# A change to a kernel

A Trainium2 kernel in raw Bass. Each change is traced through the code before it is run; then its result is given, and at the end why.

## The inputs

From the reference program:

~~~python
kernel_name = 'mk_adj_resnorm_d4_adj_r2_b6daa0'
~~~

The reference program's inputs, by name, type and shape:

~~~text
x: float32 [32, 256, 384]
adj: bool [32, 256, 256]
L0_gnn_W: float32 [12, 384, 32]
L0_gnn_b: float32 [32]
L0_gnn_w_src: float32 [12, 32, 1]
L0_gnn_w_dst: float32 [12, 32, 1]
L0_gnn_H_w: float32 [384, 384]
L0_gnn_H_b: float32 [384]
L1_gnn_Wq: float32 [384, 384]
L1_gnn_bq: float32 [384]
L1_gnn_Wk: float32 [384, 384]
L1_gnn_bk: float32 [384]
L1_gnn_Wv: float32 [384, 384]
L1_gnn_bv: float32 [384]
L1_gnn_Wf: float32 [384, 384]
L1_gnn_bf: float32 [384]
L2_gnn_Wq: float32 [384, 384]
L2_gnn_bq: float32 [384]
L2_gnn_Wk: float32 [384, 384]
L2_gnn_bk: float32 [384]
L2_gnn_Wv: float32 [384, 384]
L2_gnn_bv: float32 [384]
L2_gnn_Wf: float32 [384, 384]
L2_gnn_bf: float32 [384]
L3_gnn_Wq: float32 [384, 384]
L3_gnn_bq: float32 [384]
L3_gnn_Wk: float32 [384, 384]
L3_gnn_bk: float32 [384]
L3_gnn_Wv: float32 [384, 384]
L3_gnn_bv: float32 [384]
L3_gnn_Wf: float32 [384, 384]
L3_gnn_bf: float32 [384]
~~~

## The kernel

This version passes the check below. Parts that the changes do not touch are left out, as marked.

~~~python
import concourse.bass as bass
from concourse import mybir
from contextlib import ExitStack
F32 = mybir.dt.float32
F32R = mybir.dt.float32r
BF16 = mybir.dt.bfloat16
U8 = mybir.dt.uint8
ALU = mybir.AluOpType
ACT = mybir.ActivationFunctionType
P = 128
B, N, D = 32, 256, 384
NT = N // P
DC = D // P
# ... lines 14 to 16 left out
GAT_HEADS, GAT_DIM = 12, 32
HEADS, HEAD_DIM = 6, 64
# ... lines 19 to 23 left out
def at(per_unit, half, u, n):
    return half * (2 * per_unit) + (u * per_unit + n + START)
def start(eng, *sems):
    for s in sems:
        eng.sem_inc(s, START)
def f32(ap):
    return ap.bitcast(F32)
def every_slot(eng, first, slot):
    last = first + (HALVES - 1)
    slot(None, (first, 0), None)
    slot((first, 0), (first, 1), None)
    with eng.Fori(0, (HALVES - 1) // UNROLLED) as i:
        for pair in range(UNROLLED):
            half = first + i * UNROLLED + pair
# ... lines 38 to 41 left out
def behind(cur, prev, heads, j, lag):
    unit, h = (cur, j - lag) if j >= lag else (prev, j - lag + heads)
    return (*unit, h) if unit else None
# ... lines 45 to 51 left out
def gat_phase(nc, x, adj, y, w, w_sd, b_row, hb_rows, ident_dram, sel_dram, fold_dram, att_w, att_w_stage, att_w_loaded):
    STEPS = 9
    GROUPS = GAT_HEADS // 2
    with ExitStack() as ctx:
        def sb(name, shape, dt=F32):
            return ctx.enter_context(nc.sbuf_tensor("g_" + name, shape, dt))
        def sem(name):
            return ctx.enter_context(nc.semaphore("g_" + name))
        x_sb = [sb(f"x{p}", [P, NT, D]) for p in range(2)]
        adj_sb = [sb(f"adj{p}", [P, NT, N], U8) for p in range(2)]
        mask = [sb(f"mask{p}", [P, NT, N], BF16) for p in range(2)]
# ... lines 63 to 74 left out
        sel_src = sb("sel_src", [P, GAT_HEADS, N], F32R)
        half_neg = sb("half_neg", [P, NT])
        xt_hi, xt_lo = sb("xt_hi", [P, DC, N], F32R), sb("xt_lo", [P, DC, N], F32R)
        th = sb("th", [P, NT, D])
        tt_hi, tt_lo = sb("tt_hi", [P, DC, N], F32R), sb("tt_lo", [P, DC, N], F32R)
        sd = [sb(f"sd{p}", [P, N], F32R) for p in range(2)]
        h_split = [sb(f"h_split{p}", [P, NT, GAT_HEADS, P], F32R) for p in range(2)]
        gate = [sb(f"gate{p}", [P, NT, D]) for p in range(2)]
        v_sb = sb("v", [P, 3, NT, N])
        exps = sb("exps", [P, 4, NT, N])
# ... lines 85 to 87 left out
        pt_hi, pt_lo = sb("pt_hi", [P, 3, NT, N], F32R), sb("pt_lo", [P, 3, NT, N], F32R)
        ct = [sb(f"ct{p}", [P, GROUPS, N]) for p in range(2)]
# ... lines 90 to 98 left out
        z_ps = [ctx.enter_context(nc.psum_tensor(f"g_z{i}", [P, NT, N], F32)) for i in range(2)]
        pt_ps = [ctx.enter_context(nc.psum_tensor(f"g_pt{i}", [P, NT, N], F32)) for i in range(2)]
        cx_ps = [ctx.enter_context(nc.psum_tensor(f"g_cx{i}", [P, 512], F32)) for i in range(2)]
# ... lines 102 to 108 left out
        mask_ready, x_share, x_used = sem("mask_ready"), sem("x_share"), sem("x_used")
        pj_made = sem("pj_made")
        pj_hi = sem("pj_hi")
        hi_copied = sem("hi_copied")
        pj_read = sem("pj_read")
        back_made, back_read = sem("back_made"), sem("back_read")
        scores, lrelu, maxed = sem("scores"), sem("lrelu"), sem("maxed")
        exped, inverted = sem("exped"), sem("inverted")
        transposed, pt_hi_done, pt_split = sem("transposed"), sem("pt_hi_done"), sem("pt_split")
        contexts, ctx_read, ctx_bias, ctx_min, ctx_exp, elu_done = (
            sem("contexts"), sem("ctx_read"), sem("ctx_bias"), sem("ctx_min"), sem("ctx_exp"), sem("elu_done"))
        gate_done = sem("gate_done")
        gated, summed, bn, aggr = sem("gated"), sem("summed"), sem("bn"), sem("aggr")
        var_eps, rstd_done, ln_done = sem("var_eps"), sem("rstd_done"), sem("ln_done")
        X, H, TT, G, SD, LAST = 0, 2, 4, 6, 7, 8
# ... lines 124 to 132 left out
        T_LAG, C_LAG = 2, 4
# ... lines 134 to 137 left out
        def pj_bank(k):
            return pj_ps[BANK[k]]
# ... lines 140 to 142 left out
        def _(sp):
# ... lines 144 to 147 left out
            def store(half, u):
                held(sp, ln_done, at(NT, half, u, NT), passed)
# ... lines 150 to 174 left out
        def _(pool):
            start(pool, mask_ready, x_share, x_used, ctx_bias, summed, rstd_done, var_eps, ln_done)
# ... lines 177 to 179 left out
            def make_mask(half, u, prev):
# ... lines 181 to 183 left out
                pool.tensor_scalar(mask[u][:, :, :], adj_sb[u][:, :, :], -1.0, -MASKED_GAT, ALU.add, ALU.mult).then_inc(mask_ready, 1)
            def inverse_std(half, u, eps):
                held(pool, aggr, at(NT, half, u, NT), passed)
                pool.tensor_scalar(var[:, :], mv[:, :, 1], eps, None, ALU.add).then_inc(var_eps, 1)
                pool.wait_ge(var_eps, at(1, half, u, 1))
                pool.tensor_tensor(rstd[:, :], var[:, :], half_neg[:, :], ALU.pow).then_inc(rstd_done, 1)
            def add_bias(half, u):
                for t in range(NT):
                    pool.wait_ge(back_read, at(NT, half, u, t + 1))
                    last = pool.tensor_tensor(cx[:, t, :], cx[:, t, :], b_sb[:, :], ALU.add)
                last.then_inc(ctx_bias, 1)
            def total(half, u):
                held(pool, gated, at(1, half, u, 1), passed)
                pool.tensor_tensor(mix[:, :, :], mix[:, :, :], residual[u][:, :, :], ALU.add).then_inc(summed, 1)
            def share_of_x(half, u):
                pool.wait_ge(summed, at(1, half, u, -1))
                held(pool, gate_done, at(NT, half, u, NT), passed)
                pool.tensor_scalar(residual[u][:, :, :], gate[u][:, :, :], -1.0, 3.0, ALU.mult, ALU.add).then_inc(x_share, 1)
                pool.wait_ge(x_share, at(1, half, u, 1))
                pool.tensor_tensor(residual[u][:, :, :], residual[u][:, :, :], x_sb[u][:, :, :], ALU.mult).then_inc(x_used, 1)
            def layer_norm(half, u):
                pool.wait_ge(stored[u], half * 16 + START)
                held(pool, rstd_done, at(1, half, u, 1), passed)
                for t in range(NT):
                    pool.tensor_scalar(out_sb[u][:, t, :], mix[:, t, :], mv[:, t, 0:1], rstd[:, t:t + 1], ALU.subtract, ALU.mult).then_inc(ln_done, 1)
# ... lines 209 to 228 left out
        def _(act):
            start(act, pj_hi, lrelu, exped, pt_hi_done, ctx_read, ctx_exp, gate_done)
            act.wait_ge(consts_loaded, 7 * 16)
            for m in range(2):
                act.activation(w_hi[:, m], w_stage[:, m], ACT.Identity).then_inc(w_hi_done, 1)
            act.activation(sd_hi[:, :, :], sd_stage[:, :, :], ACT.Identity).then_inc(w_hi_done, 1)
            act.activation(hb_hi[:, :], hb_stage[:, :], ACT.Identity).then_inc(w_hi_done, 1)
            act.wait_ge(w_hi_done, 4)
            act.activation(hb[0:32, :], hb_hi[0:32, :], ACT.Identity)
            act.activation(ones[:, :], hb_stage[:, 0:P], ACT.Identity, scale=0.0, bias=1.0).then_inc(hb_ready, 1)
            act.wait_ge(zeros_ready, 2)
            def hi_of_step(half, u, k, prev):
                ps = pj_bank(k)
                act.wait_ge(pj_made, step(half, u, k) + 1)
                if k == SD:
                    act.activation(sd[u][:, :], ps[:, 0:N], ACT.Identity).then_inc(pj_hi, 1)
# ... lines 245 to 247 left out
                src = ps[:, 0:D].rearrange("p (c b e) -> p c b e", b=2, e=GAT_DIM)
                if prev:
                    act.wait_ge(contexts, at(GAT_HEADS, *prev, GAT_HEADS))
                for b, (hi, _) in enumerate(parts(u, t)):
                    last = act.activation(hi, src[:, :, b, :], ACT.Identity)
                last.then_inc(pj_hi, 1)
            def gate_tanh(half, u, k):
# ... lines 255 to 258 left out
                act.activation(gate[u][:, t, :], pj_bank(k)[:, 0:D], ACT.Tanh, scale=0.5).then_inc(gate_done, 1)
            def slot(cur, nxt, prev):
                for j in range(GAT_HEADS):
                    if cur:
                        act.wait_ge(scores, at(GAT_HEADS, *cur, j + 1))
                        act.wait_ge(exped, at(GAT_HEADS, *cur, j - 2))
                        act.activation(v_sb[:, j % 3], z_ps[j % 2][:, :, :], ACT.Relu, scale=-0.8).then_inc(lrelu, 1)
                    if head := behind(cur, prev, GAT_HEADS, j, 1):
                        half, u, h = head
                        act.wait_ge(maxed, at(GAT_HEADS, half, u, h + 1))
                        act.wait_ge(transposed, at(GAT_HEADS, half, u, h - 3))
                        for t in range(NT):
                            last = act.activation(exps[:, h % 4, t, :], v_sb[:, h % 3, t, :], ACT.Exp, scale=-1.0,
                                                  bias=nmax[:, u, h, t:t + 1], accum_out=sums[:, u, h, t:t + 1])
                        last.then_inc(exped, 1)
                    if nxt and PLAN.get(j) in HI_STEPS:
                        hi_of_step(*nxt, PLAN[j], prev)
                    if head := behind(cur, prev, GAT_HEADS, j, T_LAG):
                        half, u, h = head
                        act.wait_ge(transposed, at(GAT_HEADS, half, u, h + 1))
                        act.wait_ge(contexts, at(GAT_HEADS, half, u, h - 2))
                        act.activation(pt_hi[:, h % 3], pt_ps[h % 2][:, :, :], ACT.Identity).then_inc(pt_hi_done, 1)
                    head = behind(cur, prev, GAT_HEADS, j, C_LAG)
                    if head and head[2] % 2 == 1:
                        half, u, h = head
                        c = h // 2
                        act.wait_ge(contexts, at(GAT_HEADS, half, u, h + 1))
                        act.activation(ct[u][:, c, :], cx_ps[c % 2][:, 0:N], ACT.Identity).then_inc(ctx_read, 1)
# ... lines 287 to 293 left out
        def _(dve):
            start(dve, pj_read, hi_copied, back_read, maxed, inverted, pt_split, ctx_min, elu_done, gated, bn, aggr)
# ... lines 296 to 298 left out
            dve.tensor_copy(sel_src[:, :, :], sel[:, 1, :].unsqueeze(2).to_broadcast([P, GAT_HEADS, N])).then_inc(consts_ready, 1)
            for m in range(2):
                dve.wait_ge(w_hi_done, m + 1)
                dve.tensor_tensor(w_lo[:, m], w_stage[:, m], f32(w_hi[:, m]), ALU.subtract).then_inc(w_split, 1)
            dve.wait_ge(w_hi_done, 3)
            dve.tensor_tensor(sd_lo[:, :, :], sd_stage[:, :, :], f32(sd_hi[:, :, :]), ALU.subtract).then_inc(w_split, 1)
            dve.wait_ge(w_hi_done, 4)
            dve.tensor_tensor(hb[32:64, :], hb_stage[32:64, :], f32(hb_hi[32:64, :]), ALU.subtract).then_inc(w_split, 1)
            def lo_of_step(half, u, k):
                ps = pj_bank(k)
                if k in COPY_STEPS:
                    hi, lo, first = (xt_hi, xt_lo, X) if k < H else (tt_hi, tt_lo, TT)
                    cols = slice((k - first) * P, (k - first + 1) * P)
                    src = ps[:, 0:D].rearrange("p (c n) -> p c n", c=DC)
                    dve.wait_ge(pj_made, step(half, u, k) + 1)
                    dve.tensor_copy(hi[:, :, cols], src).then_inc(hi_copied, 1)
                    dve.wait_ge(hi_copied, at(len(COPY_STEPS), half, u, COPY_STEPS[k]))
                    dve.tensor_tensor(lo[:, :, cols], src, f32(hi[:, :, cols]), ALU.subtract).then_inc(pj_read, 1)
                    return
                dve.wait_ge(pj_hi, at(len(HI_STEPS), half, u, HI_STEPS[k]))
                if k in (H, H + 1):
                    src = ps[:, 0:D].rearrange("p (c b e) -> p c b e", b=2, e=GAT_DIM)
                    for b, (hi, lo) in enumerate(parts(u, k - H)):
                        last = dve.tensor_tensor(lo, src[:, :, b, :], f32(hi), ALU.subtract)
                    last.then_inc(pj_read, 1)
                elif k == SD:
                    for q in (1, 3):
                        rows = slice(32 * q, 32 * q + 32)
                        last = dve.tensor_tensor(sd[u][rows, :], ps[rows, 0:N], f32(sd[u][rows, :]), ALU.subtract)
                    last.then_inc(pj_read, 1)
            def invert(half, u):
                dve.wait_ge(exped, at(GAT_HEADS, half, u, GAT_HEADS))
                dve.reciprocal(recs[:, u, :, :], sums[:, u, :, :]).then_inc(inverted, 1)
            def divide(half, u, t):
                dve.wait_ge(inverted, at(1, half, u, 1))
                dve.wait_ge(back_made, at(NT, half, u, t + 1))
                dve.tensor_tensor(cx[:, t, :].rearrange("p (h e) -> p h e", e=GAT_DIM),
                                  back_bank[:, 0:D].rearrange("p (h e) -> p h e", e=GAT_DIM),
                                  recs[:, u, :, t].unsqueeze(2).to_broadcast([P, GAT_HEADS, GAT_DIM]), ALU.mult).then_inc(back_read, 1)
# ... lines 338 to 340 left out
            def elu_and_gate(half, u):
                dve.wait_ge(ctx_exp, at(1, half, u, 1))
                dve.scalar_tensor_tensor(cx[:, :, :], ce[:, :, :], -1.0, cx[:, :, :], ALU.add, ALU.max).then_inc(elu_done, 1)
                dve.wait_ge(elu_done, at(1, half, u, 1))
                dve.wait_ge(ln_done, at(NT, half, u, 0))
                dve.scalar_tensor_tensor(mix[:, :, :], gate[u][:, :, :], 1.0, cx[:, :, :], ALU.add, ALU.mult).then_inc(gated, 1)
            def statistics(half, u):
                dve.wait_ge(summed, at(1, half, u, 1))
                for t in range(NT):
                    dve.bn_stats(stats[:, t, :], mix[:, t, :]).then_inc(bn, 1)
                for t in range(NT):
                    held(dve, bn, at(NT, half, u, t + 1), passed)
                    dve.bn_aggr(mv[:, t, :], stats[:, t, :]).then_inc(aggr, 1)
            def slot(cur, nxt, prev):
                for j in range(GAT_HEADS):
                    if cur:
                        held(dve, lrelu, at(GAT_HEADS, *cur, j + 1), passed)
                        for t in range(NT):
                            last = dve.tensor_tensor_reduce(
                                out=v_sb[:, j % 3, t, :], in0=z_ps[j % 2][:, t, :], in1=v_sb[:, j % 3, t, :], scale=-1.0,
                                scalar=BIG, op0=ALU.add, op1=ALU.min, accum_out=nmax[:, cur[1], j, t:t + 1])
                        last.then_inc(maxed, 1)
# ... lines 363 to 368 left out
                    if head := behind(cur, prev, GAT_HEADS, j, T_LAG):
                        half, u, h = head
                        dve.wait_ge(pt_hi_done, at(GAT_HEADS, half, u, h + 1))
                        dve.tensor_tensor(pt_lo[:, h % 3], pt_ps[h % 2][:, :, :], f32(pt_hi[:, h % 3]), ALU.subtract).then_inc(pt_split, 1)
# ... lines 373 to 380 left out
        def _(pe):
            start(pe, pj_made, back_made, scores, transposed, contexts)
            def make_step(half, u, k, chunks):
                ps = pj_bank(k)
                if chunks[0] == 0:
                    if k == X:
                        pe.wait_ge(pj_read, reads(half, u, SD) - len(READ_STEPS))
                    elif k == TT:
                        pe.wait_ge(back_read, at(NT, half, u, -NT))
                        pe.wait_ge(pj_hi, at(len(HI_STEPS), half, u, HI_STEPS[H + 1]))
                    elif k in (X + 1, LAST):
                        pe.wait_ge(gate_done, at(NT, half, u, 0 if k == X + 1 else 1))
                    else:
                        pe.wait_ge(pj_read, reads(half, u, {H: X, H + 1: H, TT + 1: H + 1, G: TT, SD: TT + 1}[k]))
# ... lines 395 to 399 left out
                elif k in (H, H + 1, G, LAST):
                    m = 0 if k in (H, H + 1) else 1
                    t = 0 if k in (H, G) else 1
                    rows = slice(t * P, (t + 1) * P)
                    for c in chunks:
                        last = product(pe, ps[:, 0:D], (xt_hi[:, c, rows], xt_lo[:, c, rows]), (w_hi[:, m, c, :], w_lo[:, m, c, :]),
# ... lines 406 to 412 left out
                else:
                    for c in chunks:
                        last = product(pe, ps[:, 0:N], (sd_hi[:, c, :], sd_lo[:, c, :]), (tt_hi[:, c, :], tt_lo[:, c, :]),
# ... lines 416 to 418 left out
            def make_back(half, u, t, cur, nxt):
                if t == 0:
                    pe.wait_ge(ctx_read, at(GROUPS, half, u, GROUPS))
                    if nxt:
                        pe.wait_ge(pj_read, reads(*nxt, X + 1))
                    else:
                        pe.wait_ge(gate_done, at(NT, *(cur or (half, u)), NT))
                else:
                    pe.wait_ge(back_read, at(NT, half, u, t))
                for c in range(GROUPS):
                    last = pe.matmul(back_bank[:, c * 2 * GAT_DIM:(c + 1) * 2 * GAT_DIM], ct[u][:, c, t * P:(t + 1) * P], fold[:, :], start=True, stop=True)
                last.then_inc(back_made, 1)
            def slot(cur, nxt, prev):
                for j in range(GAT_HEADS):
                    if cur:
                        half, u = cur
                        if j == 0:
                            pe.wait_ge(pj_read, reads(half, u, SD))
                            pe.wait_ge(mask_ready, at(1, half, u, 1))
                        pe.wait_ge(maxed, at(GAT_HEADS, half, u, j - 1))
# ... lines 439 to 446 left out
                    if head := behind(cur, prev, GAT_HEADS, j, T_LAG):
                        half, u, h = head
                        pe.wait_ge(exped, at(GAT_HEADS, half, u, h + 1))
                        pe.wait_ge(pt_split, at(GAT_HEADS, half, u, h - 1))
                        for t in range(NT):
                            for kt in range(NT):
                                last = pe.transpose(pt_ps[h % 2][:, kt, t * P:(t + 1) * P], exps[:, h % 4, t, kt * P:(kt + 1) * P], ident[:, :])
                        last.then_inc(transposed, 1)
                    if head := behind(cur, prev, GAT_HEADS, j, C_LAG):
                        half, u, h = head
                        c = h // 2
                        pe.wait_ge(pt_split, at(GAT_HEADS, half, u, h + 1))
                        if h % 2 == 0:
                            pe.wait_ge(ctx_read, at(GROUPS, half, u, c - 1))
                        for kt in range(NT):
                            for part in (pt_lo, pt_hi):
                                last = pe.matmul(cx_ps[c % 2][:, 0:N], h_split[u][:, kt, h, :], part[:, h % 3, kt, :],
                                                 start=h % 2 == 0 and kt == 0 and part is pt_lo,
                                                 stop=h % 2 == 1 and kt == NT - 1 and part is pt_hi)
                        last.then_inc(contexts, 1)
                    if prev and j in BACK_PLAN:
                        make_back(*prev, BACK_PLAN[j], cur, nxt)
            pe.wait_ge(consts_loaded, 7 * 16)
            pe.wait_ge(consts_ready, 1)
            pe.wait_ge(w_split, 4)
            pe.wait_ge(hb_ready, 1)
            every_slot(pe, 0, slot)
# ... lines 474 to 479 stand in the diff
        def sem(name):
            return ctx.enter_context(nc.semaphore("a_" + name))
        x_sb = [sb(f"x{p}", [P, NT, D]) for p in range(2)]
        adj_sb = [sb(f"adj{p}", [P, NT, N], U8) for p in range(2)]
        mask = [sb(f"mask{p}", [P, NT, N]) for p in range(2)]
        w_hi, w_lo = sb("w_hi", [P, 4, DC, D], F32R), sb("w_lo", [P, 4, DC, D], F32R)
        bc_stage, br_stage = sb("bc_stage", [P, 3, DC]), sb("br_stage", [P, D])
        bc, br = sb("bc", [P, 3, DC]), sb("br", [P, D])
        ident = sb("ident", [P, P])
        half_neg = sb("half_neg", [P, NT])
# ... lines 490 to 505 stand in the diff
        stats = sb("stats", [P, NT, 6])
        mv = sb("mv", [P, NT, 2])
        var = sb("var", [P, NT])
        rstd = sb("rstd", [P, NT])
        out_sb = [sb(f"out{p}", [P, NT, D]) for p in range(2)]
        s_ps = [ctx.enter_context(nc.psum_tensor(f"a_s{i}", [P, NT, N], F32)) for i in range(2)]
        pt_ps = [ctx.enter_context(nc.psum_tensor(f"a_pt{i}", [P, NT, N], F32)) for i in range(2)]
        cx_ps = [ctx.enter_context(nc.psum_tensor(f"a_cx{i}", [P, 512], F32)) for i in range(2)]
        pj_ps = [ctx.enter_context(nc.psum_tensor(f"a_pj{i}", [P, 512], F32)) for i in range(2)]
        passed = sem("passed")
        x_loaded = [sem(f"x_loaded{p}") for p in range(2)]
        stored = [sem(f"stored{p}") for p in range(2)]
        ident_loaded, bias_loaded = sem("ident_loaded"), sem("bias_loaded")
        half_ready = sem("half_ready")
        w_hi_done, w_split, b_ready = sem("w_hi_done"), sem("w_split"), sem("b_ready")
        mask_ready, x_biased = sem("mask_ready"), sem("x_biased")
        pj_made = sem("pj_made")
        pj_hi = sem("pj_hi")
# ... lines 524 to 534 stand in the diff
        HI_STEPS = VS
        BACK_AT = VS + 1
        PLAN = {0: X, 2: C + 1, 3: C + 2, 4: VS}
        LATE_PLAN = {0: X + 1, 1: C, 5: VS + 1}
        BACK_PLAN, LATE_BACK_PLAN = {5: 1}, {4: 0}
        T_LAG, C_LAG = 2, 3
        def step(half, u, k):
            return at(STEPS, half, u, k)
        def pj_bank(u, k):
# ... lines 544 to 551 stand in the diff
            return y[bass.ds(half * 2 + u, 1), :, :].rearrange("o (t p) d -> p (o t) d", p=P)
        block = ctx.enter_context(nc.Block())
        def layers(eng, begin, slot):
            with eng.Fori(0, LAYERS) as layer:
                begin(layer)
                every_slot(eng, layer * HALVES, slot)
        @block.sync
        def _(sp):
            def load(pair, u):
                sp.dma_start(x_sb[u][:, :, :], samples(pair, u)).then_inc(x_loaded[u], 16)
                sp.dma_start(adj_sb[u][:, :, :], adj[bass.ds(pair * 2 + u, 1), :, :].rearrange("o (t p) d -> p (o t) d", p=P)).then_inc(x_loaded[u], 16)
# ... lines 563 to 565 left out
            def store(half, pair, u):
                held(sp, ln_done, at(NT, half, u, NT), passed)
                sp.dma_start(samples(pair, u), out_sb[u][:, :, :]).then_inc(stored[u], 16)
            def load_again(half, u, pair):
                held(sp, x_biased, at(1, half, u, 1), passed)
                load(pair, u)
            def layer_samples(layer, more):
# ... lines 573 to 575 left out
                with sp.Fori(0, HALVES - 2) as pair:
                    for u in range(2):
                        load_again(first + pair + 1, u, pair + 2)
                        store(first + pair, pair, u)
# ... lines 580 to 589 left out
            load(0, 1)
            with sp.Fori(0, LAYERS - 1) as layer:
                held(sp, w_split, layer * 4 + 4, passed)
                held(sp, b_ready, layer + 1, passed)
                load_biases(layer + 1)
                load_att_weights(sp, w, layer + 1, w_stage, w_loaded)
                layer_samples(layer, True)
            layer_samples(LAYERS - 1, False)
            for u in range(2):
# ... lines 599 to 605 stand in the diff
                if prev:
                    pool.wait_ge(maxed, at(HEADS, *prev, HEADS))
                held(pool, x_loaded[u], half * 32 + 32, passed)
                pool.tensor_scalar(mask[u][:, :, :], adj_sb[u][:, :, :], -1.0, -NEG * HEAD_DIM ** 0.5, ALU.add, ALU.mult).then_inc(mask_ready, 1)
            def add_output_bias(half, u):
                pool.wait_ge(pj_made, step(half, u, C))
                pool.wait_ge(back_read, at(NT, half, u, -NT))
# ... lines 613 to 625 stand in the diff
                pool.wait_ge(var_eps, at(1, half, u, 1))
                pool.tensor_tensor(rstd[:, :], var[:, :], half_neg[:, :], ALU.pow).then_inc(rstd_done, 1)
            def layer_norm(half, u):
                pool.wait_ge(stored[u], half * 16 + START)
                held(pool, rstd_done, at(1, half, u, 1), passed)
                for t in range(NT):
                    pool.tensor_scalar(out_sb[u][:, t, :], mix[:, t, :], mv[:, t, 0:1], rstd[:, t:t + 1], ALU.subtract, ALU.mult).then_inc(ln_done, 1)
            def begin(layer):
# ... lines 634 to 663 stand in the diff
                if k < C:
                    cols = slice((k - X) * P, (k - X + 1) * P)
                    act.activation(xt_hi[:, :, cols], ps[:, 0:D].rearrange("p (c n) -> p c n", c=DC), ACT.Identity).then_inc(pj_hi, 1)
                else:
                    c = k - C
                    for m in (Q, K):
                        last = act.activation(qk_hi[u][:, c, m, :], ps[:, m * N:(m + 1) * N], ACT.Identity, bias=bc[:, m, c:c + 1])
                    last.then_inc(pj_hi, 1)
            def begin(layer):
                act.wait_ge(w_loaded, layer * 16 + 16)
                act.wait_ge(back_made, layer * (NT * B) + START)
                for m in range(4):
                    act.activation(w_hi[:, m], w_stage[:, m], ACT.Identity).then_inc(w_hi_done, 1)
                act.wait_ge(b_ready, layer + 1)
            def slot(cur, nxt, prev):
                for j in range(HEADS):
                    if nxt and j - 1 in LATE_PLAN:
                        hi_of_step(*nxt, LATE_PLAN[j - 1])
                    if head := behind(cur, prev, HEADS, j, 1):
                        half, u, h = head
                        i = (HEADS * u + h) % 4
                        act.wait_ge(maxed, at(HEADS, half, u, h + 1))
                        act.wait_ge(transposed, at(HEADS, half, u, h - 3))
                        for t in range(NT):
                            last = act.activation(probs[:, i, t, :], logits[:, h % 2, t, :], ACT.Exp, scale=-1.0,
                                                  bias=nmax[:, u, h, t:t + 1], accum_out=sums[:, u, h, t:t + 1])
                        last.then_inc(exped, 1)
                    if cur and j == 0:
# ... lines 692 to 727 stand in the diff
                if k < C:
                    cols = slice((k - X) * P, (k - X + 1) * P)
                    dve.tensor_tensor(xt_lo[:, :, cols], ps[:, 0:D].rearrange("p (c n) -> p c n", c=DC), f32(xt_hi[:, :, cols]), ALU.subtract).then_inc(pj_read, 1)
                else:
                    c = k - C
                    for m in (Q, K):
                        last = dve.scalar_tensor_tensor(qk_lo[u][:, c, m, :], ps[:, m * N:(m + 1) * N], bc[:, m, c:c + 1],
                                                        f32(qk_hi[u][:, c, m, :]), ALU.add, ALU.subtract)
                    last.then_inc(pj_read, 1)
            def normalise(half, u, h):
                dve.wait_ge(exped, at(HEADS, half, u, h + 1))
                dve.reciprocal(recs[:, u, h, :], sums[:, u, h, :]).then_inc(inverted, 1)
                dve.wait_ge(inverted, at(HEADS, half, u, h + 1))
                for t in range(NT):
                    last = dve.tensor_scalar(probs[:, (HEADS * u + h) % 4, t, :], probs[:, (HEADS * u + h) % 4, t, :], recs[:, u, h, t:t + 1], None, ALU.mult)
                last.then_inc(normed, 1)
            def begin(layer):
                dve.wait_ge(w_loaded, layer * 16 + 16)
                dve.wait_ge(bias_loaded, layer * 32 + 32)
                dve.wait_ge(x_biased, layer * B + START)
                dve.wait_ge(ct_hi_done, layer * (DC * B) + START)
                dve.wait_ge(ct_split, layer * (DC * B) + START)
                dve.tensor_copy(bc[:, :, :], bc_stage[:, :, :])
                dve.tensor_copy(br[:, :], br_stage[:, :]).then_inc(b_ready, 1)
                dve.wait_ge(b_ready, layer + 1)
                for m in range(4):
                    dve.wait_ge(w_hi_done, layer * 4 + m + 1)
                    dve.tensor_tensor(w_lo[:, m], w_stage[:, m], f32(w_hi[:, m]), ALU.subtract).then_inc(w_split, 1)
            def add_back(half, u, t):
                dve.wait_ge(x_biased, at(1, half, u, 1))
                dve.wait_ge(ln_done, at(NT, half, u, 0))
                dve.wait_ge(back_made, at(NT, half, u, t + 1))
                dve.tensor_tensor(mix[:, t, :], back_bank(u, t)[:, 0:D], residual[u][:, t, :], ALU.add).then_inc(back_read, 1)
            def statistics(half, u):
                for t in range(NT):
                    dve.wait_ge(back_read, at(NT, half, u, t + 1))
                    dve.bn_stats(stats[:, t, :], mix[:, t, :]).then_inc(bn, 1)
                for t in range(NT):
                    held(dve, bn, at(NT, half, u, t + 1), passed)
                    dve.bn_aggr(mv[:, t, :], stats[:, t, :]).then_inc(aggr, 1)
            def slot(cur, nxt, prev):
                for j in range(HEADS):
                    if nxt and LATE_PLAN.get(j - 1) == X + 1:
                        lo_of_step(*nxt, X + 1)
                    if cur:
                        half, u = cur
                        if j == 0:
                            dve.wait_ge(mask_ready, at(1, half, u, 1))
                        dve.wait_ge(scores, at(HEADS, half, u, j + 1))
                        held(dve, exped, at(HEADS, half, u, j - 1), passed)
                        for t in range(NT):
                            last = dve.tensor_tensor_reduce(
                                out=logits[:, j % 2, t, :], in0=s_ps[j % 2][:, t, :], in1=mask[u][:, t, :], scale=-HEAD_DIM ** -0.5,
                                scalar=BIG, op0=ALU.add, op1=ALU.min, accum_out=nmax[:, u, j, t:t + 1])
                        last.then_inc(maxed, 1)
                    if nxt and LATE_PLAN.get(j - 1) == C:
                        lo_of_step(*nxt, LATE_PLAN[j - 1])
                    if prev and j - 1 in LATE_BACK_PLAN:
                        add_back(*prev, LATE_BACK_PLAN[j - 1])
# ... lines 787 to 815 stand in the diff
        @block.tensor
        def _(pe):
            def make_step(half, u, k, prev):
                ps = pj_bank(u, k)
                if k in (X, X + 1):
                    pe.wait_ge(v_read, at(NT, half, u, k - X - 1))
                    if k == X and prev:
                        pe.wait_ge(back_read, at(NT, *prev, 0))
                else:
                    pe.wait_ge(pj_read, at(HI_STEPS, half, u, k if k == C else k - 1))
                    if k == BACK_AT:
                        pe.wait_ge(back_read, at(NT, half, u, -3))
# ... lines 828 to 832 left out
                elif k < VS:
                    cols = slice((k - C) * P, (k - C + 1) * P)
                    for m in (Q, K):
                        for c in range(DC):
                            last = product(pe, ps[:, m * N:(m + 1) * N], (w_hi[:, m, c, cols], w_lo[:, m, c, cols]), (xt_hi[:, c, :], xt_lo[:, c, :]),
                                           first=c == 0, last=c == DC - 1)
                else:
                    rows = slice((k - VS) * P, (k - VS + 1) * P)
                    for c in range(DC):
                        last = product(pe, ps[:, 0:D], (xt_hi[:, c, rows], xt_lo[:, c, rows]), (w_hi[:, V, c, :], w_lo[:, V, c, :]),
                                       first=c == 0, last=c == DC - 1)
                last.then_inc(pj_made, 1)
            def make_back(half, u, t, cur, nxt):
                if t == 0:
                    pe.wait_ge(ct_split, at(DC, half, u, DC))
                if nxt:
                    pe.wait_ge(pj_read, at(HI_STEPS, *nxt, HI_STEPS))
                    pe.wait_ge(v_read, at(NT, *nxt, t))
                else:
                    pe.wait_ge(v_read, at(NT, *(cur or (half, u)), NT))
                    pe.wait_ge(back_read, at(NT, half, u, 0))
                rows = slice(t * P, (t + 1) * P)
                for c in range(DC):
# ... lines 856 to 861 stand in the diff
            def slot(cur, nxt, prev):
                for j in range(HEADS):
                    if cur:
                        half, u = cur
                        if j == 0:
                            pe.wait_ge(pj_read, at(HI_STEPS, half, u, HI_STEPS))
                        pe.wait_ge(maxed, at(HEADS, half, u, j - 1))
                        c, rows = j // 2, rows_of(j % 2)
                        for t in range(NT):
                            nodes = slice(t * P, (t + 1) * P)
                            last = product(pe, s_ps[j % 2][:, t, :], (qk_hi[u][rows, c, Q, nodes], qk_lo[u][rows, c, Q, nodes]),
                                           (qk_hi[u][rows, c, K, :], qk_lo[u][rows, c, K, :]))
                        last.then_inc(scores, 1)
                    if nxt and j in PLAN:
                        make_step(*nxt, PLAN[j], prev)
                    if prev and j in BACK_PLAN:
                        make_back(*prev, BACK_PLAN[j], cur, nxt)
                    if head := behind(cur, prev, HEADS, j, T_LAG):
# ... lines 880 to 904 stand in the diff
                        make_back(*prev, LATE_BACK_PLAN[j], cur, nxt)
            start(pe, pj_made, back_made, scores, transposed, contexts)
            pe.wait_ge(ident_loaded, 16)
            layers(pe, begin, slot)
def load_att_weights(sp, w, layer, w_stage, w_loaded):
    sp.dma_start(w_stage[:, :, :, :], w[bass.ds(layer, 1), :, :].rearrange("o p n -> p (o n)").rearrange("p (m c n) -> p m c n", m=4, c=DC)).then_inc(w_loaded, 16)
def build(nc, x, adj, gat_w, gat_sd, gat_b, gat_hb, att_w, att_b_col, att_b_row, ident, sel, fold, y):
    with ExitStack() as ctx:
        w_stage = ctx.enter_context(nc.sbuf_tensor("w_stage", [P, 4, DC, D], F32))
# ... lines 914 to 916 left out
def kernel(**inputs):
# ... lines 918 to 925 left out
    for h in range(GAT_HEADS):
        rows = slice(h * GAT_DIM, (h + 1) * GAT_DIM)
        for q, name in enumerate(("L0_gnn_w_dst", "L0_gnn_w_dst", "L0_gnn_w_src", "L0_gnn_w_src")):
            w_sd[rows, 32 * q + h] = a[name][h, :, 0]
# ... lines 930 to 951 left out
    y = nc.dram_tensor("y", (B, N, D), F32, kind="ExternalOutput").ap()
    build(nc, *drams, y)
    return run_bass_kernel_spmd(nc, [arrays], core_ids=[0]).results[0]["y"]
~~~

## The check

Each version is built for the chip and then run in the instruction-level simulator with its race detector on. The run must end, and the outputs must be finite and agree with the reference within bounds. A version can fail by a data race, a semaphore race, a deadlock, NaN or inf, wrong values, a read of memory that it has not written, or a refusal by the build. The simulator fills memory that was never written with NaN and refuses most reads of bytes that still belong to an earlier tile.

## Change 1, to the kernel above

~~~diff
--- before.py
+++ after.py
@@ -474,6 +474,7 @@
 def attention_phase(nc, y, adj, w, b_col, b_row, ident_dram, w_stage, w_loaded):
     STEPS = 7
     Q, K, V, O = range(4)
+    PT_BUFS = 4
     with ExitStack() as ctx:
         def sb(name, shape, dt=F32):
             return ctx.enter_context(nc.sbuf_tensor("a_" + name, shape, dt))
@@ -490,16 +491,13 @@
         xt_hi, xt_lo = sb("xt_hi", [P, DC, N], F32R), sb("xt_lo", [P, DC, N], F32R)
         qk_hi = [sb(f"qk_hi{p}", [P, DC, 2, N], F32R) for p in range(2)]
         qk_lo = [sb(f"qk_lo{p}", [P, DC, 2, N], F32R) for p in range(2)]
-        v = sb("v", [P, NT, D])
-        v_split_sb = [sb(f"v_split{p}", [P, NT, HEADS, P], F32R) for p in range(2)]
+        v_sb = [sb(f"v{p}", [P, NT, D]) for p in range(2)]
         logits = sb("logits", [P, 2, NT, N])
         probs = sb("probs", [P, 4, NT, N])
         nmax = sb("nmax", [P, 2, HEADS, NT])
         sums = sb("sums", [P, 2, HEADS, NT])
         recs = sb("recs", [P, 2, HEADS, NT])
-        pt_hi, pt_lo = sb("pt_hi", [P, 2, NT, N], F32R), sb("pt_lo", [P, 2, NT, N], F32R)
-        moved = sb("moved", [P, N])
-        ct = sb("ct", [P, N])
+        pt_sb = sb("pt_copy", [P, PT_BUFS, NT, N])
         ct_hi, ct_lo = sb("ct_hi", [P, DC, N], F32R), sb("ct_lo", [P, DC, N], F32R)
         residual = [sb(f"residual{p}", [P, NT, D]) for p in range(2)]
         mix = sb("mix", [P, NT, D])
@@ -524,11 +522,12 @@
         pj_read = sem("pj_read")
         v_read = sem("v_read")
         back_made, back_read = sem("back_made"), sem("back_read")
-        v_hi_done, v_split = sem("v_hi_done"), sem("v_split")
         scores, maxed, exped = sem("scores"), sem("maxed"), sem("exped")
         inverted, normed = sem("inverted"), sem("normed")
-        transposed, pt_hi_done, pt_split = sem("transposed"), sem("pt_hi_done"), sem("pt_split")
-        contexts, ct_moved, ct_added = sem("contexts"), sem("ct_moved"), sem("ct_added")
+        transposed = sem("transposed")
+        pt_even_read, pt_odd_read = sem("pt_even_read"), sem("pt_odd_read")
+        pt_read = [pt_even_read, pt_odd_read]
+        contexts = sem("contexts")
         ct_hi_done, ct_split = sem("ct_hi_done"), sem("ct_split")
         bn, aggr, var_eps, rstd_done, ln_done = sem("bn"), sem("aggr"), sem("var_eps"), sem("rstd_done"), sem("ln_done")
         X, C, VS = 0, 2, 5
@@ -544,8 +543,10 @@
             return pj_ps[(u + 1 + k) % 2]
         def back_bank(u, t):
             return pj_ps[(u + 1 + BACK_AT + t) % 2]
-        def v_parts(u, t, s):
-            return [v_split_sb[u][:, t, s::2, half * HEAD_DIM:(half + 1) * HEAD_DIM] for half in (s, 1 - s)]
+        def evictions(half, u, h):
+            return at(HEADS // 2, half, u, h // 2 + 1)
+        def pt_slot(u, h):
+            return (HEADS * u + h) % PT_BUFS
         def rows_of(s):
             return slice(s * HEAD_DIM, (s + 1) * HEAD_DIM)
         def samples(half, u):
@@ -599,7 +600,7 @@
                 sp.wait_ge(stored[u], 16 * HALVES * LAYERS + START)
         @block.gpsimd
         def _(pool):
-            start(pool, mask_ready, x_biased, v_split, rstd_done, var_eps, ln_done)
+            start(pool, mask_ready, x_biased, rstd_done, var_eps, ln_done)
             pool.memset(half_neg[:, :], -0.5).then_inc(half_ready, 1)
             pool.wait_ge(half_ready, 1)
             def make_mask(half, u, prev):
@@ -613,13 +614,6 @@
                 for t in range(NT):
                     last = pool.tensor_tensor(residual[u][:, t, :], x_sb[u][:, t, :], br[:, :], ALU.add)
                 last.then_inc(x_biased, 1)
-            def low_v(half, u, t):
-                pool.wait_ge(v_hi_done, at(NT, half, u, t + 1))
-                src = v[:, t, :].rearrange("p (h two d) -> p h two d", two=2, d=HEAD_DIM)
-                for s in range(2):
-                    hi, lo = v_parts(u, t, s)
-                    last = pool.tensor_tensor(lo, src[:, :, s, :], f32(hi), ALU.subtract)
-                last.then_inc(v_split, 1)
             def inverse_std(half, u, eps):
                 held(pool, aggr, at(NT, half, u, NT), passed)
                 pool.tensor_scalar(var[:, :], mv[:, :, 1], eps, None, ALU.add).then_inc(var_eps, 1)
@@ -634,30 +628,21 @@
                 pool.wait_ge(b_ready, layer + 1)
             def slot(cur, nxt, prev):
                 for j in range(HEADS):
-                    if cur and j == 0:
-                        low_v(*cur, 1)
                     if nxt and j == 0:
                         make_mask(*nxt, prev)
                     if nxt and j == 5:
                         add_output_bias(*nxt)
-                        low_v(*nxt, 0)
                     if prev and j == 5:
                         inverse_std(*prev, EPS)
                         layer_norm(*prev)
             layers(pool, begin, slot)
         @block.scalar
         def _(act):
-            start(act, pj_hi, v_read, v_hi_done, exped, pt_hi_done, ct_moved, ct_hi_done)
+            start(act, pj_hi, v_read, exped, pt_even_read, ct_hi_done)
             def copy_v(half, u, t):
                 act.wait_ge(pj_made, step(half, u, VS + t) + 1)
-                act.wait_ge(v_split, at(NT, half, u, 0))
-                act.activation(v[:, t, :], pj_bank(u, VS + t)[:, 0:D], ACT.Identity).then_inc(v_read, 1)
-            def hi_of_v(half, u, t):
-                act.wait_ge(v_read, at(NT, half, u, t + 1))
-                src = v[:, t, :].rearrange("p (h two d) -> p h two d", two=2, d=HEAD_DIM)
-                for s in range(2):
-                    last = act.activation(v_parts(u, t, s)[0], src[:, :, s, :], ACT.Identity)
-                last.then_inc(v_hi_done, 1)
+                act.wait_ge(contexts, at(DC, half, u, -DC))
+                act.activation(v_sb[u][:, t, :], pj_bank(u, VS + t)[:, 0:D], ACT.Identity).then_inc(v_read, 1)
             def hi_of_step(half, u, k):
                 ps = pj_bank(u, k)
                 act.wait_ge(pj_made, step(half, u, k) + 1)
@@ -692,36 +677,25 @@
                         copy_v(*cur, 1)
                     if nxt and j in PLAN and PLAN[j] < VS:
                         hi_of_step(*nxt, PLAN[j])
-                    if head := behind(cur, prev, HEADS, j, T_LAG):
+                    head = behind(cur, prev, HEADS, j, T_LAG)
+                    if head and head[2] % 2 == 0:
                         half, u, h = head
                         act.wait_ge(transposed, at(HEADS, half, u, h + 1))
-                        act.wait_ge(contexts, at(HEADS, half, u, h - 1))
-                        act.activation(pt_hi[:, h % 2], pt_ps[h % 2][:, :, :], ACT.Identity).then_inc(pt_hi_done, 1)
-                    head = behind(cur, prev, HEADS, j, C_LAG + 1)
-                    if head and head[2] % 2 == 1:
-                        half, u, h = head
-                        c = h // 2
-                        act.wait_ge(ct_added, at(DC, half, u, c + 1))
-                        act.wait_ge(back_made, at(NT, half, u, 0))
-                        act.activation(ct_hi[:, c, :], ct[:, :], ACT.Identity, bias=bc[:, V, c:c + 1]).then_inc(ct_hi_done, 1)
+                        act.wait_ge(contexts, at(DC, half, u, h // 2 - 1))
+                        act.activation(pt_sb[:, pt_slot(u, h)], pt_ps[0][:, :, :], ACT.Identity).then_inc(pt_even_read, 1)
                     head = behind(cur, prev, HEADS, j, C_LAG)
                     if head and head[2] % 2 == 1:
                         half, u, h = head
                         c = h // 2
-                        act.wait_ge(contexts, at(HEADS, half, u, h + 1))
-                        act.wait_ge(ct_added, at(DC, half, u, c))
-                        for s in range(2):
-                            last = act.activation(moved[rows_of(s), :], cx_ps[(3 * u + c) % 2][rows_of(1 - s), s * N:(s + 1) * N], ACT.Identity)
-                        last.then_inc(ct_moved, 1)
-                    if cur and j == 0:
-                        hi_of_v(*cur, 1)
+                        act.wait_ge(contexts, at(DC, half, u, c + 1))
+                        act.wait_ge(back_made, at(NT, half, u, 0))
+                        act.activation(ct_hi[:, c, :], cx_ps[(DC * u + c) % 2][:, 0:N], ACT.Identity, bias=bc[:, V, c:c + 1]).then_inc(ct_hi_done, 1)
                     if nxt and PLAN.get(j) == VS:
                         copy_v(*nxt, 0)
-                        hi_of_v(*nxt, 0)
             layers(act, begin, slot)
         @block.vector
         def _(dve):
-            start(dve, pj_read, back_read, maxed, inverted, normed, pt_split, ct_added, ct_split, bn, aggr)
+            start(dve, pj_read, back_read, maxed, inverted, normed, pt_odd_read, ct_split, bn, aggr)
             def lo_of_step(half, u, k):
                 ps = pj_bank(u, k)
                 dve.wait_ge(pj_hi, at(HI_STEPS, half, u, k + 1))
@@ -787,29 +761,22 @@
                     if head := behind(cur, prev, HEADS, j, 1):
                         normalise(*head)
                     pair = behind(cur, prev, HEADS, j, C_LAG + 1)
-                    pair = pair if pair and pair[2] % 2 == 1 else None
-                    if pair:
+                    if pair and pair[2] % 2 == 1:
                         half, u, h = pair
                         c = h // 2
-                        dve.wait_ge(ct_moved, at(DC, half, u, c + 1))
-                        dve.wait_ge(ct_split, at(DC, half, u, c))
-                        for s in range(2):
-                            rows = rows_of(s)
-                            last = dve.tensor_tensor(ct[rows, :], cx_ps[(3 * u + c) % 2][rows, s * N:(s + 1) * N], moved[rows, :], ALU.add)
-                        last.then_inc(ct_added, 1)
+                        dve.wait_ge(ct_hi_done, at(DC, half, u, c + 1))
+                        dve.scalar_tensor_tensor(ct_lo[:, c, :], cx_ps[(DC * u + c) % 2][:, 0:N], bc[:, V, c:c + 1], f32(ct_hi[:, c, :]),
+                                                 ALU.add, ALU.subtract).then_inc(ct_split, 1)
                     if nxt and PLAN.get(j, VS) < VS:
                         lo_of_step(*nxt, PLAN[j])
                     if prev and j in BACK_PLAN:
                         add_back(*prev, BACK_PLAN[j])
-                    if head := behind(cur, prev, HEADS, j, T_LAG):
-                        half, u, h = head
-                        dve.wait_ge(pt_hi_done, at(HEADS, half, u, h + 1))
-                        dve.tensor_tensor(pt_lo[:, h % 2], pt_ps[h % 2][:, :, :], f32(pt_hi[:, h % 2]), ALU.subtract).then_inc(pt_split, 1)
-                    if pair:
-                        half, u, h = pair
-                        c = h // 2
-                        dve.wait_ge(ct_hi_done, at(DC, half, u, c + 1))
-                        dve.scalar_tensor_tensor(ct_lo[:, c, :], ct[:, :], bc[:, V, c:c + 1], f32(ct_hi[:, c, :]), ALU.add, ALU.subtract).then_inc(ct_split, 1)
+                    head = behind(cur, prev, HEADS, j, T_LAG)
+                    if head and head[2] % 2 == 1:
+                        half, u, h = head
+                        dve.wait_ge(transposed, at(HEADS, half, u, h + 1))
+                        dve.wait_ge(contexts, at(DC, half, u, h // 2 - 1))
+                        dve.tensor_copy(pt_sb[:, pt_slot(u, h)], pt_ps[1][:, :, :]).then_inc(pt_odd_read, 1)
                     if prev and j == 5:
                         statistics(*prev)
             layers(dve, begin, slot)
@@ -856,6 +823,18 @@
                     last = product(pe, back_bank(u, t)[:, 0:D], (ct_hi[:, c, rows], ct_lo[:, c, rows]), (w_hi[:, O, c, :], w_lo[:, O, c, :]),
                                    first=c == 0, last=c == DC - 1)
                 last.then_inc(back_made, 1)
+            def pair_of_contexts(half, u, last_head):
+                c = last_head // 2
+                pe.wait_ge(pt_even_read, evictions(half, u, last_head - 1))
+                pe.wait_ge(pt_odd_read, evictions(half, u, last_head))
+                pe.wait_ge(v_read, at(NT, half, u, NT))
+                pe.wait_ge(ct_split, at(DC, half, u, c - 1))
+                for kt in range(NT):
+                    for s in range(2):
+                        h = 2 * c + s
+                        last = pe.matmul(cx_ps[(DC * u + c) % 2][rows_of(s), 0:N], v_sb[u][:, kt, h * HEAD_DIM:(h + 1) * HEAD_DIM], pt_sb[:, pt_slot(u, h), kt, :],
+                                         start=kt == 0, stop=kt == NT - 1)
+                last.then_inc(contexts, 1)
             def begin(layer):
                 pe.wait_ge(w_split, layer * 4 + 4)
                 pe.wait_ge(back_read, layer * (NT * B) + START)
@@ -880,25 +859,14 @@
                         half, u, h = head
                         i = (HEADS * u + h) % 4
                         pe.wait_ge(normed, at(HEADS, half, u, h + 1))
-                        pe.wait_ge(pt_split, at(HEADS, half, u, h - 1))
+                        pe.wait_ge(pt_read[h % 2], evictions(half, u, h - 2))
                         for t in range(NT):
                             for kt in range(NT):
                                 last = pe.transpose(pt_ps[h % 2][:, kt, t * P:(t + 1) * P], probs[:, i, t, kt * P:(kt + 1) * P], ident[:, :])
                         last.then_inc(transposed, 1)
-                    if head := behind(cur, prev, HEADS, j, C_LAG):
-                        half, u, h = head
-                        c = h // 2
-                        pe.wait_ge(pt_split, at(HEADS, half, u, h + 1))
-                        if h == 0:
-                            pe.wait_ge(v_split, at(NT, half, u, NT))
-                        if h % 2 == 0:
-                            pe.wait_ge(ct_added, at(DC, half, u, c - 1))
-                        cols = slice(h % 2 * N, (h % 2 + 1) * N)
-                        for kt in range(NT):
-                            for part in (pt_lo, pt_hi):
-                                last = pe.matmul(cx_ps[(3 * u + c) % 2][:, cols], v_split_sb[u][:, kt, h, :], part[:, h % 2, kt, :],
-                                                 start=kt == 0 and part is pt_lo, stop=kt == NT - 1 and part is pt_hi)
-                        last.then_inc(contexts, 1)
+                    head = behind(cur, prev, HEADS, j, C_LAG)
+                    if head and head[2] % 2 == 1:
+                        pair_of_contexts(*head)
                     if nxt and j in LATE_PLAN:
                         make_step(*nxt, LATE_PLAN[j], prev)
                     if prev and j in LATE_BACK_PLAN:
~~~

### Trace

1. The hunks in order.
- Hunk 1: adds `PT_BUFS = 4`.
- Hunk 2: `v` and `v_split_sb` become `v_sb[0..1]` (F32). `pt_hi`/`pt_lo` become `pt_sb` with 4 slots. `moved` and `ct` go.
- Hunk 3: drops `v_hi_done`, `v_split`, `pt_hi_done`, `pt_split`, `ct_moved`, `ct_added`; adds `pt_even_read`, `pt_odd_read`. `contexts` now counts pairs.
- Hunk 4: adds `evictions` and `pt_slot`; drops `v_parts`.
- Hunks 5 to 7 (gpsimd): start list, `low_v` and its two calls removed.
- Hunk 7 also (scalar): `copy_v` writes `v_sb[u]`; `hi_of_v` removed.
- Hunk 8 (scalar slot): even heads copy `pt_ps[0]`; `ct_hi` is read straight from `cx_ps` and moves from lag `C_LAG + 1` to lag `C_LAG`.
- Hunk 9 (vector slot): `ct_lo` from `cx_ps`; odd heads copy `pt_ps[1]`.
- Hunks 10 and 11 (tensor): `pair_of_contexts` added; the transpose waits on `pt_read[h % 2]`; the old context block goes.

2. `pt_sb` slots. For u=0, heads 0..5 use slots 0,1,2,3,0,1; for u=1, 2,3,0,1,2,3; 12 % 4 = 0 continues the ring. Does a copy overwrite a slot still to be read? Head h replaces head h-4, which belongs to pair h//2 - 2. `act.wait_ge(contexts, at(DC, half, u, h // 2 - 1))` asks for h//2 - 1 pairs, so pairs through h//2 - 2. For h=0 it asks for two pairs of the previous unit, and slot 0 last held that unit's head 2, pair 1. The vector wait is the same expression. Closed by those waits.

3. `pt_ps` reuse. Transpose of h waits `evictions(half, u, h - 2)`: for h=2 it is 0+1 = 1 even copy; for h=0, -2//2+1 = 0, so all three even copies of earlier units; for h=1, -1//2+1 = 0 likewise. Each semaphore has one incrementing engine: `pt_even_read` on scalar, `pt_odd_read` on vector, each started there. Closed.

4. `pair_of_contexts`. Stationary operand `v_sb[u][:, kt, 64 columns]` is F32 on 128 partitions; moving operand `pt_sb[..., kt, :]` is F32, 256 wide; output is 64 partitions at 0 or 64, 1 KiB of one bank. Do the two interleaved groups clear each other's bits? The Trainium skill's PSUM page states that a first matmul clears one bank over only the quadrants it writes. s=0 covers quadrants 0 and 1, s=1 quadrants 2 and 3, so the groups are independent. The tensor engine page allows column tiles at an output start partition of 64. Both operands have producers: `v_read` at NT covers both `t`, and the two eviction waits cover heads 2c and 2c+1. Nothing illegal appears.

5. `cx_ps[(DC * u + c) % 2]`. Pair c reuses the bank of pair c-2, and `pe.wait_ge(ct_split, at(DC, half, u, c - 1))` covers pairs through c-2. Vector reads after `ct_hi_done`, c+1, so scalar has finished its read of that bank before vector starts. Closed.

6. `v_sb[u]`. `copy_v` waits `contexts, at(DC, half, u, -DC)`: with DC = 3 that is every unit up to two before the current one, which is the previous user of the same u. Closed.

7. The moved `ct_hi` step. The new scalar code at one `j` runs, in order:
`act.wait_ge(contexts, at(DC, half, u, c + 1))`
`act.wait_ge(back_made, at(NT, half, u, 0))`
the `ct_hi` activation, and then
`if nxt and PLAN.get(j) == VS: copy_v(*nxt, 0)`.
With `C_LAG = 3`, `behind(cur, prev, HEADS, 4, 3)` gives (cur, head 1), odd. So at j=4 scalar waits for both back products of the previous unit, and only afterwards copies v for `nxt`, since `PLAN` has `4: VS`. Can both back products be made while scalar stands there?

8. First slot with a predecessor: cur=(0,1), prev=(0,0), nxt=(1,0), layer 0. The scalar wait value is at(2, 0, 1, 0) = 2 + START. `back_made` starts at START by `start(pe, ...)` and rises by one per `make_back`, so it needs t=0 and t=1 of unit (0,0).
- t=0 is issued at tensor j=4 (`LATE_BACK_PLAN` is `{4: 0}`). It needs `ct_split` 3 for (0,0), all `HI_STEPS` of `nxt` read, and `v_read` at(2, 1, 0, 0) = 4 + START. Pairs 1 and 2 of (0,0) reach scalar at j=0 and j=2 of this slot, vector follows at j=1 and j=3, the last hi step C+2 is at j=3, and `v_read` gets its fourth count from `copy_v(*cur, 1)` at j=0. Nothing there depends on scalar passing j=4.
- t=1 is issued at tensor j=5 (`BACK_PLAN` is `{5: 1}`). It runs `pe.wait_ge(v_read, at(NT, *nxt, t))` = at(2, 1, 0, 1) = 5 + START.

9. Who supplies the fifth `v_read`? `v_read` is incremented only in `copy_v`, called as `copy_v(*cur, 1)` at j=0 and `copy_v(*nxt, 0)` at j=4. By this point (0,0) gave two and (0,1) two, total 4 + START. The fifth is `copy_v((1,0), 0)`, which stands behind the scalar wait of step 7 on the same engine. Thus scalar waits for `back_made` = 2 + START, the second of those comes from tensor j=5, and tensor j=5 waits for `v_read` = 5 + START from scalar. This is a closed cycle.

10. Does START slack or another writer break it? `start` adds exactly START to each of these semaphores and `at` adds the same START, so there is no slack. The tensor wait is not superfluous either: `back_bank(0, 1)` is index (0+1+6+1) % 2 = 0 and `pj_bank(0, 5)` is (0+1+5) % 2 = 0, so v's step for `nxt` occupies the very bank. Old order for comparison: `ct_hi` ran at lag `C_LAG + 1`, head 1 at j=5, after `copy_v(*nxt, 0)` at j=4. Only the removed `moved` copy was at j=4, without a `back_made` wait. The change of lag made the cycle.

11. Earlier slots. slot(None, (0,0), None) has no head. In slot((0,0), (0,1), None) the wait is at(2,0,0,0) = START, already met by `start`. So the kernel goes through the graph phase and the first attention unit, then stops in the next slot.

12. Remaining places. Gpsimd loses only `low_v` and its waits; `mask_ready`, `x_biased` and the norm waits are unchanged. Vector's `ct_lo` reads one PSUM operand with an SBUF scalar and an SBUF tensor, within the one-PSUM-tensor rule. `ct_lo` overwrites the previous unit's values only after `ct_hi_done`, itself behind `back_made`. SBUF use shrinks. The removed names do not appear in the printed remainder of `attention_phase`. No race or build refusal turns up ahead of the cycle.

13. Weighing: slots, banks and counts of the new pair scheme agree. The one fault is the wait cycle between scalar j=4 and tensor j=5 in the first slot that has both `prev` and `nxt`. It holds on every schedule, because each queue is in order at these waits. The forecast is a deadlock.

Verdict before the run: it deadlocks (chance of passing: 3 in 100).

### Result

The version deadlocked.

~~~text
DeadlockException: Deadlock detected!
simulate(): machine quiescent with 29 timeline(s) still parked — deadlock:
  core 0 I-10622: parked on SemWait { wait: SyncWait { sync_type: semaphore, id: 161, ant_name: Some("a_back_made"), wait_mode: sem_ge_reg, wait_value: None, wait_reg: Some("Activation_tmp_10619") }, receive_overhead_ns: 8 }
  core 0 I-12064: parked on SemWait { wait: SyncWait { sync_type: semaphore, id: 165, ant_name: Some("a_exped"), wait_mode: sem_ge_reg, wait_value: None, wait_reg: Some("DVE_tmp_12032") }, receive_overhead_ns: 7 }
  core 0 I-14234: parked on SemWait { wait: SyncWait { sync_type: semaphore, id: 160, ant_name: Some("a_v_read"), wait_mode: sem_ge_reg, wait_value: None, wait_reg: Some("PE_tmp_14231") }, receive_overhead_ns: 29 }
[cut]
~~~

## Trying a fix

Steps 7 to 9 found this: `Activation_tmp_10619` on `a_back_made` is scalar's wait at j=4, `PE_tmp_14231` on `a_v_read` is tensor's at j=5. `DVE_tmp_12032` on `a_exped` fits vector stalled behind scalar. The message is cut. Scalar must supply `copy_v(*nxt, 0)` before waiting.

~~~diff
--- before.py
+++ after.py
@@ -684,4 +684,6 @@
                         act.wait_ge(contexts, at(DC, half, u, h // 2 - 1))
                         act.activation(pt_sb[:, pt_slot(u, h)], pt_ps[0][:, :, :], ACT.Identity).then_inc(pt_even_read, 1)
+                    if nxt and PLAN.get(j) == VS:
+                        copy_v(*nxt, 0)
                     head = behind(cur, prev, HEADS, j, C_LAG)
                     if head and head[2] % 2 == 1:
@@ -691,6 +693,4 @@
                         act.wait_ge(back_made, at(NT, half, u, 0))
                         act.activation(ct_hi[:, c, :], cx_ps[(DC * u + c) % 2][:, 0:N], ACT.Identity, bias=bc[:, V, c:c + 1]).then_inc(ct_hi_done, 1)
-                    if nxt and PLAN.get(j) == VS:
-                        copy_v(*nxt, 0)
             layers(act, begin, slot)
         @block.vector
~~~

`copy_v(*nxt, 0)` needs only tensor's VS step at j=4 and contexts finished at j=2, so the fifth `v_read` arrives before scalar waits for `back_made`. Tensor's second `make_back` at j=5 then needs nothing behind that wait, and vector's `add_back` still precedes its own wait for `ct_hi_done`. No count or buffer changes. The remaining risk is a race or a numerical fault in the new F32 context path, hidden so far by the deadlock. Chance of passing: 86 in 100.

The patched version passed the check.

The pass confirms the cycle is gone; the patched version was not run on a chip. The patch cures the fault and keeps both waits, changing only scalar's order; scalar still stands at j=4 until tensor's j=5. In the forecast, "vector's `add_back` still precedes" holds for t=0 only: `add_back(*prev, BACK_PLAN[j])`, t=1, follows the `ct_hi_done` wait, harmlessly. Returning the `ct_hi` step to lag `C_LAG + 1` would also put its wait behind `copy_v(*nxt, 0)`.

## Why change 1 failed

The rule: an engine meets its waits in program order, so an increment that stands behind a wait on the same engine cannot help to satisfy it. Before the change, scalar's `back_made` wait fell at j=5 for head 1, after `copy_v(*nxt, 0)` at j=4.

A chip would hang too (not run): the waits are semaphore waits in the program, and the Trainium skill's page on hangs lists unsatisfiable semaphore waits as a cause.

The trace in hindsight. The trace's forecast was right. Steps 7 to 9 decided it, and they recount correctly, as do the shared bank (8 % 2 = 0 and 6 % 2 = 0) and the slot order in step 10. Step 11 is loose where it says that the kernel goes through the first attention unit, since by step 8 the stop comes before that unit's second back product. Step 8's triple of units rests on left-out lines of `every_slot`, and the message does not confirm which unit parked. The `a_` names place the three printed waits in the attention phase, but do not show that the earlier attention slots passed. The patched version, which differs only in where `copy_v(*nxt, 0)` stands, supports the closures on `pt_sb`, `cx_ps` and `v_sb` in the simulator.

To carry over. When a change moves a wait earlier, or an increment later, in an engine's program order, check whether the wait now precedes an increment of that engine that the awaited engine needs first, directly or through other engines.
